# A change to a kernel

A Trainium2 kernel in raw Bass. Each change is traced through the code before it is run; then its result is given, and at the end why.

## The inputs

From the reference program:

~~~python
kernel_name = 'mk_adaln_attn_ffn_d1_seqx_r4_8f3e18'
~~~

The reference program's inputs, by name, type and shape:

~~~text
x: float32 [2, 1024, 256]
itok_Sx32_0_1023: int32 [1024, 32]
condB_uprev: float32 [2]
condB_tauraws: float32 [2]
cond_256: float32 [2, 64]
condB_bn2: float32 [2]
cond_1024: float32 [2, 256]
mask_SxS_bk0: bool [1024, 1024]
mask_Sx32_bk1: bool [1024, 32]
L0_cond_Wq: float32 [256, 256]
L0_cond_bq: float32 [256]
L0_cond_Wk: float32 [256, 256]
L0_cond_bk: float32 [256]
L0_cond_Wv: float32 [256, 256]
L0_cond_bv: float32 [256]
L0_cond_Wo: float32 [256, 256]
L0_cond_bo: float32 [256]
L0_attn_W_kqv: float32 [768, 256]
L0_attn_b_kqv: float32 [768]
L0_attn_W_proj: float32 [256, 256]
L0_attn_b_proj: float32 [256]
L0_cond2_tau_ctx: float32 []
L0_cond2_Wg: float32 [256, 512]
L0_cond2_bg: float32 [256]
L0_cond2_Wn1: float32 [64, 256]
L0_cond2_bn1: float32 [64]
L0_cond2_Wsoma: float32 [256, 256]
L0_cond2_bsoma: float32 [256]
L0_cond2_Wtemp: float32 [256, 256]
L0_cond2_btemp: float32 [256]
L0_cond2_Wout: float32 [256, 256]
L0_cond2_gamma: float32 [256]
L0_cond2_beta: float32 [256]
L0_ffn_router_w: float32 [8, 256]
L0_ffn_rg: float32 [8, 256, 1024]
L0_ffn_ru: float32 [8, 256, 1024]
L0_ffn_rd: float32 [8, 1024, 256]
L0_ffn_sg: float32 [256, 2048]
L0_ffn_su: float32 [256, 2048]
L0_ffn_sd: float32 [2048, 256]
~~~

## The kernel

This version passes the check below. Parts that the changes do not touch are left out, as marked.

~~~python
from contextlib import ExitStack
import concourse.bass as bass
from concourse import mybir
ALU = mybir.AluOpType
ACT = mybir.ActivationFunctionType
AX = mybir.AxisListType
F32 = mybir.dt.float32
BF16 = mybir.dt.bfloat16
U8 = mybir.dt.uint8
I32 = mybir.dt.int32
U32 = mybir.dt.uint32
P = 128
B, S, D, H = 2, 1024, 256, 16
DH = D // H
T = B * S
DC = D // P
NT = S // P
HALF = 512
NH = S // HALF
QUAD = 4
NQ = H // QUAD
# ... lines 22 to 25 left out
SPANS = P // K_SPARSE
SPAN = S // SPANS
# ... lines 28 to 30 left out
PARTS = 3
# ... lines 32 to 40 left out
I_R, I_S = 4 * D, 8 * D
CAP = max(int(1.25 * T / E), 1)
# ... lines 43 to 55 stand in the diff
CHUNKS = T // HALF
TPC = HALF // P
# ... lines 58 to 62 left out
CB = dict(ident=(0, P), neg_qk=(P, P), neg_kq=(2 * P, P), before=(3 * P, P), ones=(4 * P, P), iota=(5 * P, P))
CB_W = 6 * P
JOBS = [(att, b, q) for att, b in ((0, 0), (0, 1), (1, 0), (1, 1)) for q in range(NQ)]
class Signal:
    def __init__(self, handle, keys, step=1):
        self.handle, self.step = handle, step
        self.value = {k: (i + 1) * step for i, k in enumerate(keys)}
        self.total = len(self.value) * step
    def after(self, key):
        return self.handle, self.value[key]
    @property
    def end(self):
        return self.handle, self.total
class Psum:
# ... lines 77 to 80 left out
    def tile(self, key):
        return self.tiles[self.turn[key][0]]
    def filled(self, key):
        i, n = self.turn[key]
        return self.full[i], n + 1
    def emptied(self, key):
        i, n = self.turn[key]
        return self.empty[i], n + 1
# ... lines 89 to 93 left out
    def empty_sem(self, key):
        return self.empty[self.turn[key][0]]
class Waits:
    def __init__(self, engine):
        self.engine, self.known = engine, {}
    def wait_ge(self, mark):
        handle, value = mark
        if value > self.known.get(id(handle), 0):
# ... lines 102 to 113 stand in the diff
        if u[0] in BANKED:
            due = [(wait - 1, part) for wait, part in due]
# ... lines 116 to 122 stand in the diff
    return [("max", n, h, qt, half) for h in range(QUAD) for qt in range(NT) for half in range(NH)
            if not causal or half * HALF < (qt + 1) * P]
def max_width(u):
    _, n, _, qt, half = u
# ... lines 127 to 132 stand in the diff
    for u in items:
        out.append((lo + (hi - lo) * at / total, u))
        at += cost(u)
    return out
def cut(items, share, cost):
    total, at, k = sum(cost(u) for u in items), 0.0, 0
# ... lines 139 to 152 left out
def max_stream(n):
# ... lines 154 to 157 left out
    mine, after = of_job(n + 1), of_job(n + 2)
    if n:
        mine = cut(mine, 1 - LEAD, max_cost)[1]
    after = cut(after, 1 - LEAD, max_cost)[0]
    out = spread(mine, 0, LEAD, max_cost) if mine else []
    if n + 1 < len(JOBS):
        steps = finish(n + 1) + [None] + [("turn", n + 1)]
        out += [(LEAD + k / (QUAD * NT), u) for k, u in enumerate(steps) if u]
    return out + (spread(after, LEAD, 1, max_cost) if after else [])
def piece_units(n, kt):
# ... lines 168 to 187 stand in the diff
        if n + 2 < len(JOBS):
            plan.append(("stack", n + 2))
        values = [("v", att, b, kt) for kt in range(NT)] if q == 0 else []
        if (att, b, q) == (0, 1, 0):
            values.append(("w2load",))
        cost = [250 + S - first_of(att, u // QUAD) for u in range(QUAD * NT)]
        ends = [sum(cost[:u + 1]) / sum(cost) for u in range(QUAD * NT)]
# ... lines 195 to 202 stand in the diff
                plan += values[:2]
                values = values[2:]
# ... lines 205 to 226 stand in the diff
        plan.append(("o", n))
        if q % 2:
            extras += [("num", att, b, q // 2)] + GAP + [("inv", att, b, q // 2)] + GAP + [("times", att, b, q // 2)]
        if (att, b, q) == (1, 0, 0):
            plan.append(("mixload",))
        if (att, b, q) == (1, 0, 1):
# ... lines 233 to 240 stand in the diff
    plan = [("ctx", b)] + products("n1")
    for d in range(ND):
        plan += products("mod", d)
    for mc in range(DC):
# ... lines 245 to 247 left out
    for mc in range(DC):
        plan += products("soma", mc)
    for mc in range(DC):
# ... lines 251 to 258 left out
    plan = []
# ... lines 260 to 263 left out
        for _ in range(STEPS_PER_COLUMN):
# ... lines 265 to 268 left out
    plan = [("mixprep",)] + mix_plan(0)
# ... lines 270 to 298 left out
def build(nc, A, out):
    with ExitStack() as ctx:
        def sem(name):
            return ctx.enter_context(nc.semaphore(name))
        def signal(name, keys, step=1):
            return Signal(sem(name), keys, step)
        def sb(name, shape, dt=F32, scope=None):
            return (scope or ctx).enter_context(nc.sbuf_tensor("sb_" + name, shape, dt))
        def dram(name, shape, dt):
            return nc.dram_tensor(name, shape, dt, kind="Internal").ap()
# ... lines 309 to 311 left out
        count_d = dram("count_qk", [NT, P, S], BF16)
        countT_d = dram("count_kq", [NT, P, S], BF16)
# ... lines 314 to 320 left out
        def of(*kinds):
            return [u for u in PLAN if u[0] in kinds]
# ... lines 323 to 331 left out
                    keys += [("xT", u[1], c) for c in range(DC)]
            return keys
# ... lines 334 to 340 stand in the diff
        for u in TAIL:
            if u[0] == "down" and u[3] == 0:
                acc_keys.append(("acc", u[1], u[2]))
        BK = Psum(bank, [sem(f"bank_full{i}") for i in range(2)], [sem(f"bank_empty{i}") for i in range(2)], bank_uses())
        SC = Psum(wide[:2], [sem(f"wide_full{i}") for i in range(2)], [sem(f"wide_empty{i}") for i in range(2)],
# ... lines 346 to 350 left out
        C = {k: cb[:, a:a + n] for k, (a, n) in CB.items()}
        xT = sb("xT", [P, DC, T])
        weight = sb("weight", [P, NT, S])
# ... lines 354 to 382 left out
        def s1(name, shape, dt=F32):
            return sb(name, shape, dt, ph1)
        w_kqv = s1("w_kqv", [P, DC, 3 * D])
        wo = s1("w_o", [P, DC, D])
        bcol = s1("bias_cols", [P, 6, DC])
# ... lines 388 to 392 left out
        bias = s1("bias", [P, NT, S], BF16)
        prob = s1("prob", [P, N_PROB, S])
        v_aug = s1("v_aug", [P, NT, H, HB])
        o_raw = s1("o_raw", [P, 2, S])
        o_norm = s1("o_norm", [P, DC, S])
# ... lines 398 to 405 stand in the diff
        mrow = s1("mrow", [PARTS * QUAD, 1, S], BF16)
        idx_i = o_raw[:, 0, 0:SPAN].bitcast(I32)
        key_lo, key_hi = o_raw[:, 0, SPAN:2 * SPAN], o_raw[:, 0, 2 * SPAN:3 * SPAN]
# ... lines 409 to 411 left out
        fl = [flags[:, i, :] for i in range(10)]
        counts = prob[:, 0:4, :].rearrange("p a b -> p (a b)").bitcast(BF16).rearrange("p (k q) -> p k q", k=NT)
        hot_hi = bias[:].rearrange("p a b -> p (a b)").rearrange("p (t c) -> p t c", c=SPANS * NT)
        hots = [weight[:, 2 * i:2 * i + 2].rearrange("p a b -> p (a b)").bitcast(BF16)
# ... lines 416 to 430 stand in the diff
            (0, 1): [(o_norm[:, 1, k * HALF:(k + 1) * HALF], *late_parts[k]) for k in range(2)],
        }
        SPLIT[1, 0] = SPLIT[1, 1] = SPLIT[0, 1]
# ... lines 434 to 460 left out
        before = s2("before", [P, B * NT + 1, E], BF16)
# ... lines 462 to 479 left out
        expert_w = [w_slot(0), w_slot(1)]
        load = {k: signal(f"load_{k}", range(n), 16) for k, n in dict(
# ... lines 482 to 499 stand in the diff
        den_in = signal("load_den", [(*u, par) for u in PAIRS for par in range(2)], 16)
        inv_out = signal("store_inverse", PAIRS, 16)
# ... lines 502 to 505 left out
        pvdone = signal("pe_pv", of("pv"))
# ... lines 507 to 521 stand in the diff
        exp2_a = signal("act_exp", [u for u in of("score") if to_pool(*u[1:])])
        weigh_p = signal("pool_weigh", [u[1:] for u in of("score") if to_pool(*u[1:])])
        mix_d = signal("dve_mix", [u for u in of("gated", "inner", "temporal")])
# ... lines 525 to 554 left out
        for u in ATT:
            if u[0] == "score":
                prob_at[u[1:]] = len(prob_use)
                prob_use.append(("score", u[1], u[2] // QUAD))
        def prob_tile(key):
            return prob[:, prob_at[key] % N_PROB, :]
# ... lines 561 to 573 stand in the diff
        def parts_stored(att, b):
            return [parts_done[k].after((att, b, 1, DC - 1, k, PARTS - 1)) for k in range(2)]
# ... lines 576 to 588 left out
        def _(e):
# ... lines 590 to 604 left out
            for o in range(0, SLOTS, P * S * DC // D):
                n = min(P * S * DC // D, SLOTS - o)
                e.dma_start(slots_in[o:o + n, :].rearrange("(p k) n -> p (k n)", p=P),
                            zeros[:, 0:n * D // P]).then_inc(zero_done.handle, 16)
            e.dma_start(slots_out[SLOTS:SLOTS + 1, :], zeros[0:1, 0:D]).then_inc(zero_done.handle, 16)
            w.wait_ge(SC.emptied(COUNTED))
            e.dma_start(countT_d.rearrange("k p q -> p k q"), counts).then_inc(count_kq_done.handle, 16)
            for u in ATT:
                kind = u[0]
                if kind == "third":
# ... lines 615 to 622 stand in the diff
                    n = u[1]
                    att, b, q = JOBS[n]
                    i = n % 3
                    for mark in parts_stored(att, b):
                        w.wait_ge(mark)
# ... lines 628 to 638 left out
                    e.dma_start(stack_q[5 * DH:6 * DH, i].rearrange("d h t -> d (h t)"), one_part(0, 0, 1)).then_inc(sig, 16)
# ... lines 640 to 673 stand in the diff
                    for h in range(QUAD):
                        e.dma_start(stack_q[ROWS:ROWS_M, n % 3, h],
                                    mrow[h * PARTS:(h + 1) * PARTS, 0]).then_inc(mrow_done.handle, 16)
                elif kind == "o":
                    n = u[1]
                    if n >= 2:
                        was = PAIRS[n // 2 - 1]
                        w.wait_ge(num_in.after((*was, 1)))
# ... lines 682 to 684 left out
                elif kind == "num":
                    _, att, b, c = u
                    k = PAIRS.index(u[1:])
                    w.wait_ge(zero_done.end)
                    w.wait_ge(o_out.after(2 * k + 1))
                    if k:
                        w.wait_ge(inv_out.after(PAIRS[k - 1]))
# ... lines 692 to 698 stand in the diff
                        e.dma_start(o_norm[half_rows, c], src[:, 0:DH]).then_inc(num_in.handle, 16)
# ... lines 700 to 728 left out
            for u in TAIL:
# ... lines 730 to 739 left out
                elif kind == "fetch":
# ... lines 741 to 745 left out
                    rows = slots_in[x * CAP:(x + 1) * CAP, :]
# ... lines 747 to 749 left out
                elif kind == "eout":
                    x = u[1]
                    w.wait_ge(PV.emptied(("acc", "e", x)))
                    rows = slots_out[x * CAP:(x + 1) * CAP, :]
# ... lines 754 to 762 left out
        def _(e):
# ... lines 764 to 771 left out
            e.memset(o_norm[:], 0.0).then_inc(zeroed.handle, 1)
            w.wait_ge(zeroed.end)
            w.wait_ge(load["small"].end)
            for att in range(2):
                if att:
                    w.wait_ge(scaled.after("b0"))
                e.tensor_scalar(bcol[:, 2 * att], bcol[:, 2 * att], SCALE, None, ALU.mult).then_inc(scaled.handle, 1)
            w.wait_ge(scaled.after("b1"))
# ... lines 780 to 786 stand in the diff
                elif u[0] == "times":
                    w.wait_ge(num_in.after((*u[1:], 1)))
                    w.wait_ge(inv_in.after(u[1:]))
                    e.tensor_tensor(o_norm[:, u[3]], o_norm[:, u[3]], inv_b, ALU.mult).then_inc(times_p.handle, 1)
                elif u in exp2_a.value:
                    n, kt = u[1], u[2] // QUAD
# ... lines 793 to 822 left out
        def _(e):
# ... lines 824 to 831 left out
            for g in range(GROUPS):
                w.wait_ge(SC.filled(("count", g)))
                e.activation(counts.rearrange("p k (s t) -> p s k t", s=SPANS)[:, :, :, g * GROUP:(g + 1) * GROUP],
                             SC.tile(("count", g))[:].rearrange("p (t s k) -> p s k t", s=SPANS, k=NT),
                             ACT.Copy).then_inc(SC.empty_sem(("count", g)), 1)
            for u in ATT:
                kind = u[0]
                if kind == "product":
                    _, att, b, qk, mc, h = u
                    k = PRODUCTS[att, b].index(u)
                    done_k = parts_done[chain_set(u)]
                    w.wait_ge(scaled.after("b1"))
# ... lines 844 to 862 stand in the diff
                    top, rem, rem2 = (mneg[:, i] for i in range(3))
                    part = mpart[:, n % 2, :, :, k // 2].rearrange("p n h -> p h n")
                    if n >= 2:
                        w.wait_ge(BK.filled(("turn", n - 2)))
# ... lines 867 to 902 stand in the diff
                    first = first_of(JOBS[n][0], v // QUAD)
                    sc, p = SC.tile(u), prob_tile(u[1:])
                    w.wait_ge(SC.filled(u))
# ... lines 906 to 908 left out
                    for mark in prob_vacant(u[1:]):
                        w.wait_ge(mark)
# ... lines 911 to 932 left out
                elif kind == "y":
                    _, b, mc, half = u
# ... lines 935 to 940 left out
                    e.activation(y1[:, mc, half * HALF:(half + 1) * HALF], BK.tile(u)[:], ACT.Identity,
                                 bias=bcol[:, 4, mc:mc + 1]).then_inc(BK.empty_sem(u), 1)
            def act_out(u, dst, fn, bias_):
                h = u[-1]
                w.wait_ge(BK.filled(u))
                e.activation(dst[:, h * HALF:(h + 1) * HALF], BK.tile(u)[0:dst.shape[0]], fn,
                             bias=bias_).then_inc(BK.empty_sem(u), 1)
# ... lines 948 to 1022 left out
        def _(e):
            w = Waits(e)
            w.wait_ge(flag_a.after("exp_u"))
            sf = flag_d.handle
            e.tensor_scalar(fl[2], fl[1], LAMBDA_MAX, None, ALU.mult).then_inc(sf, 1)
            w.wait_ge(flag_d.after("lam"))
            e.tensor_scalar(fl[3], fl[2], SPARSE_THRESHOLD, None, ALU.is_ge).then_inc(sf, 1)
            w.wait_ge(flag_d.after("sparse"))
            e.tensor_scalar(fl[4], fl[3], -1.0, 1.0, ALU.mult, ALU.add).then_inc(sf, 1)
# ... lines 1032 to 1041 stand in the diff
            e.tensor_tensor(fl[9], fl[4], fl[8], ALU.subtract).then_inc(sf, 1)
            si = index_d.handle
            w.wait_ge(load["idx"].end)
            e.tensor_copy(key, idx_i).then_inc(si, 1)
            w.wait_ge(index_d.after("copy"))
            e.tensor_scalar(wrap, key, 0.0, float(S), ALU.is_lt, ALU.mult).then_inc(si, 1)
            w.wait_ge(index_d.after("neg"))
# ... lines 1049 to 1070 left out
            for g in range(GROUPS):
                ts = slice(g * GROUP, (g + 1) * GROUP)
                e.tensor_tensor(hot_hi[:, ts], spans[:].unsqueeze(1).broadcast_to([P, GROUP, SPANS * NT]),
                                hi16[:, ts].unsqueeze(2).broadcast_to([P, GROUP, SPANS * NT]),
                                ALU.is_equal).then_inc(hot_d.handle, 1)
                if g >= len(hots):
                    w.wait_ge(SC.filled(("count", g - len(hots))))
                e.tensor_tensor(hots[g % len(hots)], C["iota"].unsqueeze(1).broadcast_to([P, GROUP, P]),
                                lo16[:, ts].unsqueeze(2).broadcast_to([P, GROUP, P]),
# ... lines 1080 to 1101 stand in the diff
                    n = JOBS.index((att, b, 0))
                    if n:
                        w.wait_ge(pvdone.after(LAST_PV[n - 1]))
                    w.wait_ge(BK.filled(u))
                    e.tensor_tensor(v_aug[:, kt, :, 0:DH], BK.tile(u)[:, 0:D].rearrange("p (h d) -> p h d", h=H),
                                    bv[:, att, :].rearrange("p (h d) -> p h d", h=H),
                                    ALU.add).then_inc(BK.empty_sem(u), 1)
                elif kind == "max":
                    _, n, h, qt, half = u
                    att, b, q = JOBS[n]
                    lo, hi = half * HALF, min((half + 1) * HALF, (qt + 1) * P if att else S)
                    acc = rowmax[:, n % 2, h, qt, half:half + 1]
                    w.wait_ge(const_done.end)
                    if n >= 2:
                        w.wait_ge(top_d.after(("fin", n - 2, 0)))
                    w.wait_ge(BK.filled(u))
# ... lines 1118 to 1126 stand in the diff
                    top, rem, rem2 = (mneg[:, i] for i in range(3))
                    part = [mpart[:, n % 2, :, :, i].rearrange("p n h -> p h n") for i in range(2)]
                    st = top_d.handle
                    if k == 0:
                        for mark in [BK.emptied(v) for v in MAXES[n][-2:]]:
                            w.wait_ge(mark)
# ... lines 1133 to 1140 left out
                    elif k == 2:
                        w.wait_ge(top_a.after(("fin", n, 1)))
                        e.scalar_tensor_tensor(out=rem, in0=top, scalar=-1.0, in1=part[0], op0=ALU.mult,
                                               op1=ALU.subtract).then_inc(st, 1)
                    else:
                        w.wait_ge(top_a.after(("fin", n, 3)))
# ... lines 1147 to 1173 stand in the diff
                    p = prob_tile((n, v))
                    key_ = ("score", n, v)
                    w.wait_ge(exp_a.after(key_))
                    w.wait_ge(weight_d.after((JOBS[n][1], v // QUAD)))
                    for mark in prob_vacant((n, v)):
                        w.wait_ge(mark)
# ... lines 1180 to 1184 left out
                elif kind == "resid":
                    _, b, mc, half = u
# ... lines 1187 to 1191 left out
            for u in TAIL:
# ... lines 1193 to 1226 left out
                elif kind == "gated":
                    _, b, mc = u
# ... lines 1229 to 1400 left out
        def _(e):
# ... lines 1402 to 1411 left out
            for u in ATT:
                kind = u[0]
                if kind == "product":
                    _, att, b, qk, mc, h = u
# ... lines 1416 to 1428 left out
                elif kind == "v":
                    _, att, b, kt = u
                    w.wait_ge(scaled.after(att))
                    if att:
                        src = [y1[:, c] for c in range(DC)]
                        for v in OUTS[0, b][-2:]:
                            w.wait_ge(BK.emptied(v))
                    else:
                        src = [xT[:, c, b * S:(b + 1) * S] for c in range(DC)]
                        w.wait_ge(load[f"x{b}"].end)
                    w.wait_ge(BK.vacant(u))
                    for c in range(DC):
# ... lines 1441 to 1452 stand in the diff
                    causal = JOBS[n][0]
                    lo, hi = half * HALF, min((half + 1) * HALF, (qt + 1) * P if causal else S)
# ... lines 1455 to 1472 left out
                elif kind == "score":
                    _, n, v = u
                    kt, g = divmod(v, QUAD)
                    causal = JOBS[n][0]
                    first = first_of(causal, kt)
# ... lines 1478 to 1481 left out
                    for half in range(NH):
                        lo, hi = max(half * HALF, first), (half + 1) * HALF
# ... lines 1484 to 1491 left out
                elif kind == "pv":
                    _, n, kt, lo, hi = u
# ... lines 1494 to 1504 left out
                elif kind in ("y", "resid"):
                    _, b, mc, half = u
# ... lines 1507 to 1706 left out
    A = {k: nc.dram_tensor(k, v.shape, mybir.dt.from_np(v.dtype), kind="ExternalInput").ap()
         for k, v in arrays.items()}
# ... lines 1709 to 1712 left out
~~~

## The check

Each version is built for the chip and then run in the instruction-level simulator with its race detector on. The run must end, and the outputs must be finite and agree with the reference within bounds. A version can fail by a data race, a semaphore race, a deadlock, NaN or inf, wrong values, a read of memory that it has not written, or a refusal by the build. The simulator fills memory that was never written with NaN and refuses most reads of bytes that still belong to an earlier tile.

## Change 1, to the kernel above

~~~diff
--- before.py
+++ after.py
@@ -43,13 +43,14 @@
 SLOTS = E * CAP
 TILES = [(0, P), (P, P), (2 * P, CAP - 2 * P)]
 PIECE = HALF
-PIECES_AT = (0, 1, 0, 1)
+PIECES_AT = (0, 0, 1, 1)
 LEAD = 0.6
 FIN_STEPS = 6
 STACK_LOADS = 6
 PAUSE = ("pause",)
-GAP = [PAUSE] * 5
-POOL_HEADS = (0, 2)
+GAP = [PAUSE] * 8
+POOL_HEADS = ((0, 2), (0, 1, 2))
+SPLIT_FIRST, SPLIT_AT = (1, 1, 1), (1, 4, 5)
 BANKED = ("product", "v", "max", "turn", "y", "resid")
 STEPS_PER_COLUMN = 2
 COLUMNS_S, COLUMNS_R = I_S // P, I_R // P
@@ -102,12 +103,13 @@
             self.known[id(handle)] = value
             self.engine.wait_ge(handle, value)
 def to_pool(n, u):
-    return JOBS[n][0] == 0 and u % QUAD in POOL_HEADS
+    kt, g = divmod(u, QUAD)
+    return JOBS[n][0] == 0 and g in POOL_HEADS[kt % 2]
 def first_of(att, kt):
     return kt * P if att else 0
 def projection(att, b):
     return [("product", att, b, qk, mc, h) for qk in range(2) for mc in range(DC) for h in range(NH)]
-def with_splits(plan):
+def with_splits(plan, at):
     out, due = [], []
     for u in plan:
         out.append(u)
@@ -116,7 +118,7 @@
             out += [part for wait, part in due if wait == 0]
             due = [(wait, part) for wait, part in due if wait]
         if u[0] == "product":
-            due += [(1, ("second", *u[1:])), (3, ("third", *u[1:]))]
+            due += [(wait, (part, *u[1:])) for wait, part in zip(at, ("second", "middle", "third"))]
     return out + [part for _, part in sorted(due, key=lambda z: z[0])]
 def maxima(n):
     causal = JOBS[n][0] == 1
@@ -127,6 +129,9 @@
     return min((half + 1) * HALF, (qt + 1) * P if JOBS[n][0] else S) - half * HALF
 def finish(n):
     return [("fin", n, k) for k in range(FIN_STEPS)]
+def halves(chains):
+    n = len(chains) // 2
+    return [[z for u in part for z in (u, PAUSE, PAUSE)] for part in (chains[:n], chains[n:])]
 def spread(items, lo, hi, cost):
     total = sum(cost(u) for u in items)
     at, out = 0.0, []
@@ -168,20 +173,21 @@
     first = first_of(JOBS[n][0], kt)
     return [("pv", n, kt, max(lo, first), lo + PIECE) for lo in range(0, S, PIECE) if first < lo + PIECE]
 def attention_plan():
-    first = with_splits(projection(0, 0))
+    first = with_splits(projection(0, 0), SPLIT_FIRST)
     plan = [("stack", 0)]
     steps = maxima(0)
     for t in range(NT):
-        plan += [("kb_load", 0, t), ("kb", 0, t), steps.pop(0), steps.pop(0)]
+        plan += [("turn_count", t), ("kb", 0, t), steps.pop(0), steps.pop(0)]
     plan.append(("stack", 1))
     made = 0
     for k, f in enumerate(steps):
         plan.append(f)
         if k % 6 == 5 and made < NT:
-            plan += [("kw_load", 0, made), ("kw", 0, made)]
+            plan += [("kw_load", 0, made), ("kw", 0, made), ("kw_sum", 0, made)]
             made += 1
     plan += finish(0) + [("turn", 0)]
-    extras = projection(0, 1)
+    extras, more = halves(projection(0, 1))
+    late = []
     for n, (att, b, q) in enumerate(JOBS):
         causal = att == 1
         next_weights = (att, b, q) == (0, 0, NQ - 1)
@@ -195,8 +201,8 @@
         steps = [(0.9 * k / len(extras), 0, k, f) for k, f in enumerate(extras)]
         steps += [(at, 1, k, f) for k, (at, f) in enumerate(max_stream(n))]
         steps = [(at, f) for at, _, _, f in sorted(steps)]
-        extras = []
-        waiting, fresh, late = [], None, None
+        extras, more = more, []
+        waiting, fresh = [], None
         for u in range(QUAD * NT + 1):
             kt, g = divmod(u, QUAD)
             if u:
@@ -205,22 +211,22 @@
             if g == 0:
                 plan += waiting
                 waiting = []
+            while steps and (u >= QUAD * NT or steps[0][0] < ends[u]):
+                plan.append(steps.pop(0)[1])
             if u < QUAD * NT:
                 plan.append(("score", n, u))
-            while steps and (u >= QUAD * NT or steps[0][0] < ends[u]):
-                plan.append(steps.pop(0)[1])
             if fresh is not None:
                 if not causal and not to_pool(n, fresh):
                     plan.append(("weigh", n, fresh))
                 if fresh % QUAD == QUAD - 1:
                     waiting += piece_units(n, fresh // QUAD)
                     if next_weights:
-                        late = fresh // QUAD
-                        plan.append(("kw_load", 1, late))
+                        t = fresh // QUAD
+                        late += [(n, u, ("kw_load", 1, t)), (n, u + 3, ("kw", 1, t)), (n, u + 5, ("kw_sum", 1, t))]
+                        late.sort()
             fresh = u if u < QUAD * NT else None
-            if late is not None and (g == 3 or u == QUAD * NT):
-                plan.append(("kw", 1, late))
-                late = None
+            while late and (n - late[0][0]) * QUAD * NT + u >= late[0][1]:
+                plan.append(late.pop(0)[2])
             k = PIECES_AT[g] if u < QUAD * NT else len(waiting)
             plan += waiting[:k]
             waiting = waiting[k:]
@@ -233,8 +239,11 @@
             plan.append(("woload",))
         if q == NQ - 1:
             outs = [("y" if att == 0 else "resid", b, mc, half) for mc in range(DC) for half in range(NH)]
-            extras += GAP + outs + (projection(1, b) if att == 0 else [])
-    return first + with_splits([u for u in plan + extras if u != PAUSE])
+            extras += GAP + outs
+            if att == 0:
+                one, more = halves(projection(1, b))
+                extras += one
+    return first + with_splits([u for u in plan + extras if u != PAUSE], SPLIT_AT)
 def mix_plan(b):
     def products(name, *key):
         return [(name, b, *key, h) for h in range(NH)]
@@ -334,7 +343,7 @@
         def score_uses():
             keys = [("count", g) for g in range(GROUPS)]
             for u in PLAN:
-                if u[0] in ("score", "gu") or (u[0] == "kb_load" and u[1] == 0):
+                if u[0] in ("score", "gu") or u[0] == "turn_count":
                     keys.append(u)
             return keys
         acc_keys = [("job", n) for n in range(len(JOBS))]
@@ -398,8 +407,8 @@
         y1 = s1("y_prior", [P, DC, S])
         den = s1("den", [P, S * 2 * QUAD // P])
         tab = s1("tables", [P, 2, S], BF16)
-        tab8 = s1("tables8", [P, 2, S], U8)
-        lo16, hi16 = (y1[:, i, 0:SPAN // 2].bitcast(BF16) for i in range(2))
+        junk = s1("junk", [P, 2, HALF], BF16)
+        lo16, hi16 = (y1[:, i, S - SPAN // 2:S].bitcast(BF16) for i in range(2))
         rowmax = s1("rowmax", [P, 2, QUAD, NT, 2])
         mneg = s1("mneg", [P, 3, QUAD, NT])
         mpart = s1("mpart", [P, 2, NT, QUAD, PARTS], BF16)
@@ -416,15 +425,15 @@
                 .rearrange("p (t r) -> p t r", r=P) for i in range(NT // 2)]
         one = v_aug[:, 0, 0, DH:DH + 1]
         count_row = [prob[:, 6, i * HALF:(i + 1) * HALF].bitcast(BF16) for i in range(2)]
-        spare = y1[:, 0, :]
-        tab_w = (spare[:, 0:HALF].bitcast(BF16), spare[:, HALF:HALF + S // 4].bitcast(U8))
+        listed_w = [y1[:, i, 0:HALF].bitcast(BF16) for i in range(2)]
+        prior_w = [y1[:, i, HALF:HALF + S // 4].bitcast(U8) for i in range(2)]
         inv_b = o_raw[:, 0, :]
         idle = [stack_q[:, 2].rearrange("p h t -> p (h t)"),
                 prob[:, 4:6].rearrange("p a t -> p (a t)").bitcast(BF16)]
         tabs = tab[:].rearrange("p a t -> p (a t)")
-        tabs8 = tab8[:].rearrange("p a t -> p (a t)").bitcast(BF16)
-        late_parts = [tuple(tabs[:, j * HALF:(j + 1) * HALF] for j in range(PARTS)),
-                      (tabs[:, 3 * HALF:4 * HALF], tabs8[:, 0:HALF], tabs8[:, HALF:2 * HALF])]
+        first = o_norm[:, 0].bitcast(BF16)
+        late_parts = [(first[:, 2 * k * HALF:(2 * k + 1) * HALF], first[:, (2 * k + 1) * HALF:(2 * k + 2) * HALF],
+                       tabs[:, k * HALF:(k + 1) * HALF]) for k in range(2)]
         SPLIT = {
             (0, 0): [(z[:, 0:2 * HALF].bitcast(F32), *(z[:, (2 + j) * HALF:(3 + j) * HALF] for j in range(PARTS)))
                      for z in idle],
@@ -482,18 +491,16 @@
             cb=1, idx=3, cf=1, x0=1, x1=1, w1=1, w2=1, wo=1, small=3, mix=13, wproj=1, sg=1, su=1, sd=1).items()}
         zero_done = signal("zero_slots", range(4), 16)
         count_kq_done = signal("count_kq_stored", range(1), 16)
-        count_qk_done = signal("count_qk_stored", range(NT), 16)
+        count_qk_done = [signal(f"count_qk_stored{k}", range(k, NT, 2), 16) for k in range(2)]
         parts_done = [signal(f"parts_store{k}", [(*u[1:], p) for u in of("third") if (u[4] * NH + u[5]) % 2 == k
                                                  for p in range(PARTS)], 16) for k in range(2)]
         stack_in = [signal(f"load_stack{k}", [(u[1], j) for u in of("stack") if u[1] % 3 == k
                                             for j in range(STACK_LOADS)], 16)
                     for k in range(3)]
         mrow_done = signal("store_mrow", [(u[1], h) for u in of("turn") for h in range(QUAD)], 16)
-        tab_keys = [u for u in of("kb_load", "kw_load") if u[0] == "kb_load" or u[1] == 0]
-        TAB = {u: i % 2 for i, u in enumerate(tab_keys)}
-        tab_in = [signal(f"load_tables{k}", [(u, j) for u in tab_keys if TAB[u] == k for j in range(1 + (u[1] == 1))], 16)
-                  for k in range(2)]
-        tab_w_in = signal("load_weight_tables", [(u, j) for u in of("kw_load") if u[1] == 1 for j in range(2)], 16)
+        tab_in = [signal(f"load_tables{k}", [u for u in of("kb_load") if u[2] % 2 == k], 16) for k in range(2)]
+        prior_in = [signal(f"load_prior{k}", [u for u in of("kw_load") if u[2] % 2 == k], 16) for k in range(2)]
+        listed_in = [signal(f"load_listed{k}", [u for u in of("kw_load") if u[1] and u[2] % 2 == k], 16) for k in range(2)]
         PAIRS = [u[1:] for u in of("num")]
         o_out = signal("store_o", range(len(JOBS)), 16)
         num_in = signal("load_num", [(*u, par) for u in PAIRS for par in range(2)], 16)
@@ -507,15 +514,15 @@
         const_done = signal("pool_const", ["ones", 0, 1, 2, "rowmax"])
         zeroed = signal("pool_zero", ["slots"])
         flag_a = signal("act_flag", ["exp_u", "exp_lam"])
-        flag_d = signal("dve_flag", ["lam", "sparse", "dense", "neg", "cap", "lam_dense", "minus", "keep", "rest"])
+        flag_d = signal("dve_flag", ["lam", "sparse", "dense", "neg", "cap", "keep", "rest"])
         index_d = signal("dve_index", ["copy", "neg", "wrap", "clamp"] + list(range(1, NT)) +
                          ["lo", "listed", "far", "hi", "lo16", "hi16"])
         hot_d = signal("dve_onehot", [(g, k) for g in range(GROUPS) for k in ("hi", "lo")])
-        tables_a = signal("act_tables", of("kb", "kw"))
-        bias_d = signal("dve_bias", [(u[1], u[2], k) for u in of("kb") for k in ("unlisted", "sum")])
-        weight_d = signal("dve_weight", [u[1:] for u in of("kw")])
-        split_d = signal("dve_split", of("third"))
-        split_a = signal("act_split", of("product", "second"))
+        tables_a = signal("act_tables", of("kw"))
+        bias_d = signal("dve_bias", [u[1:] for u in of("kb")])
+        weight_d = signal("dve_weight", [u[1:] for u in of("kw_sum")])
+        split_p = signal("pool_split", of("second", "third"))
+        split_a = signal("act_split", of("middle"))
         top_d = signal("dve_top", [u for u in of("fin") if u[2] % 2 == 0])
         top_a = signal("act_top", [u for u in of("fin") if u[2] % 2])
         exp_a = signal("act_exp_wide", [u for u in of("score") if JOBS[u[1]][0] == 0 and not to_pool(*u[1:])])
@@ -561,13 +568,15 @@
         def prob_vacant(key):
             i = prob_at[key] - N_PROB
             if i < 0:
-                return [count_qk_done.end, count_kq_done.end, weight_d.after((0, NT - 1))] + parts_stored(0, 0)
+                return [z.end for z in count_qk_done] + [count_kq_done.end, weight_d.after((0, NT - 1))] + parts_stored(0, 0)
             _, n, kt = prob_use[i]
             return [pvdone.after(LAST_OF_KT[n, kt])]
         OUTS = {(att, b): [u for u in of("resid" if att else "y") if u[1] == b] for att in range(2) for b in range(B)}
         PRODUCTS = {(att, b): [u for u in of("product") if u[1:3] == (att, b)] for att in range(2) for b in range(B)}
         MAXES = {n: [u for u in of("max") if u[1] == n] for n in range(len(JOBS))}
         TOKS = of("tok")
+        IN_JUNK = {u: i for i, u in enumerate([u for u in of("max") if JOBS[u[1]][0] == 0])}
+        JUNKED = list(IN_JUNK)
         COUNTED = ("count", GROUPS - 1)
         def chain_set(u):
             return (u[4] * NH + u[5]) % 2
@@ -615,8 +624,8 @@
                     _, att, b, qk, mc, h = u
                     k = chain_set(u)
                     for part, buf in enumerate(SPLIT[att, b][k][1:]):
-                        w.wait_ge((split_a.after(("product", *u[1:])), split_a.after(("second", *u[1:])),
-                                   split_d.after(u))[part])
+                        w.wait_ge((BK.emptied(("product", *u[1:])), split_a.after(("middle", *u[1:])),
+                                   split_p.after(u))[part])
                         dst = parts[att, b, qk, part, :, mc * H // DC:(mc + 1) * H // DC, h * HALF:(h + 1) * HALF]
                         e.dma_start(dst.rearrange("d h t -> h d t"), buf).then_inc(parts_done[k].handle, 16)
                 elif kind == "stack":
@@ -640,34 +649,31 @@
                     e.dma_start(stack_k[0:3 * DH, i].rearrange("d h t -> d (h t)"), one_part(1, 0, 3)).then_inc(sig, 16)
                     e.dma_start(stack_k[3 * DH:5 * DH, i].rearrange("d h t -> d (h t)"), one_part(1, 1, 2)).then_inc(sig, 16)
                     e.dma_start(stack_k[5 * DH:6 * DH, i].rearrange("d h t -> d (h t)"), one_part(1, 2, 1)).then_inc(sig, 16)
-                elif kind in ("kb_load", "kw_load") and u in TAB:
+                elif kind == "turn_count":
+                    t = u[1]
+                    w.wait_ge(SC.emptied(u))
+                    e.dma_start(count_d[t], count_row[t % 2]).then_inc(count_qk_done[t % 2].handle, 16)
+                elif kind == "kb_load":
                     _, b, t = u
-                    i = TAB[u]
-                    before_ = [v for v in tab_keys if TAB[v] == i]
-                    k = before_.index(u)
-                    if k:
-                        was = before_[k - 1]
-                        w.wait_ge(bias_d.after((was[1], was[2], "sum")) if was[0] == "kb_load"
-                                  else weight_d.after(was[1:]))
-                    if b:
-                        for mark in parts_stored(0, 1):
-                            w.wait_ge(mark)
-                    rows = slice(t * P, (t + 1) * P)
-                    e.dma_start(tab8[:, i, :], A["prior" if kind == "kb_load" else "priorT"].bitcast(U8)[rows, :]
-                                ).then_inc(tab_in[i].handle, 16)
-                    if b:
-                        w.wait_ge(count_qk_done.end)
-                        e.dma_start(tab[:, i, :], count_d[t]).then_inc(tab_in[i].handle, 16)
-                    elif kind == "kb_load":
-                        w.wait_ge(SC.emptied(u))
-                        e.dma_start(count_d[t], count_row[t % 2]).then_inc(count_qk_done.handle, 16)
+                    for mark in parts_stored(0, 1):
+                        w.wait_ge(mark)
+                    for z in count_qk_done:
+                        w.wait_ge(z.end)
+                    if t >= 2:
+                        w.wait_ge(bias_d.after((b, t - 2)))
+                    e.dma_start(tab[:, t % 2, :], count_d[t]).then_inc(tab_in[t % 2].handle, 16)
                 elif kind == "kw_load":
                     _, b, t = u
-                    if t:
-                        w.wait_ge(weight_d.after((b, t - 1)))
-                    e.dma_start(tab_w[1], A["priorT"].bitcast(U8)[t * P:(t + 1) * P, :]).then_inc(tab_w_in.handle, 16)
-                    w.wait_ge(count_kq_done.end)
-                    e.dma_start(tab_w[0], countT_d[t]).then_inc(tab_w_in.handle, 16)
+                    w.wait_ge(hot_d.end)
+                    if t >= 2:
+                        w.wait_ge(weight_d.after((b, t - 2)))
+                    elif b:
+                        w.wait_ge(weight_d.after((0, NT - 2 + t)))
+                    e.dma_start(prior_w[t % 2], A["priorT"].bitcast(U8)[t * P:(t + 1) * P, :]
+                                ).then_inc(prior_in[t % 2].handle, 16)
+                    if b:
+                        w.wait_ge(count_kq_done.end)
+                        e.dma_start(listed_w[t % 2], countT_d[t]).then_inc(listed_in[t % 2].handle, 16)
                 elif kind == "turn":
                     n = u[1]
                     w.wait_ge(BK.emptied(u))
@@ -692,7 +698,7 @@
                     if k >= DC:
                         w.wait_ge(BK.filled(OUTS[PAIRS[k - DC][0:2]][-1]))
                     if c and (att, b) != (1, 1):
-                        w.wait_ge(split_d.after(("third", *PRODUCTS[((0, 1), (1, 0), (1, 1))[k // DC]][-1][1:])))
+                        w.wait_ge(split_p.after(("third", *PRODUCTS[((0, 1), (1, 0), (1, 1))[k // DC]][-1][1:])))
                     for par in range(2):
                         src = o_d[par].rearrange("(h r) t -> h r t", r=HB)
                         half_rows = slice(par * P // 2, (par + 1) * P // 2)
@@ -780,7 +786,15 @@
             w.wait_ge(load["w1"].end)
             e.tensor_scalar(w_kqv[:, :, 0:D], w_kqv[:, :, 0:D], SCALE, None, ALU.mult).then_inc(scaled.handle, 1)
             for u in ATT:
-                if u[0] == "w2load":
+                if u[0] == "second":
+                    val, hi, mid, lo = SPLIT[u[1], u[2]][chain_set(u)]
+                    w.wait_ge(BK.emptied(("product", *u[1:])))
+                    e.tensor_tensor(val, val, hi, ALU.subtract).then_inc(split_p.handle, 1)
+                elif u[0] == "third":
+                    val, hi, mid, lo = SPLIT[u[1], u[2]][chain_set(u)]
+                    w.wait_ge(split_a.after(("middle", *u[1:])))
+                    e.tensor_tensor(lo, val, mid, ALU.subtract).then_inc(split_p.handle, 1)
+                elif u[0] == "w2load":
                     w.wait_ge(load["w2"].end)
                     e.tensor_scalar(w_kqv[:, :, D:2 * D], w_kqv[:, :, D:2 * D], SCALE, None,
                                     ALU.mult).then_inc(scaled.handle, 1)
@@ -844,19 +858,22 @@
                     if k >= 2:
                         w.wait_ge(done_k.after((*PRODUCTS[att, b][k - 2][1:], PARTS - 1)))
                     elif (att, b) == (0, 1):
-                        w.wait_ge(bias_d.after((0, NT - 1, "sum")))
-                        w.wait_ge(weight_d.after((0, NT - 1)))
+                        w.wait_ge(zero_done.end)
                     elif (att, b) == (1, 0):
-                        w.wait_ge(bias_d.after((1, NT - 1, "sum")))
+                        w.wait_ge(bias_d.after((1, NT - 1)))
+                        w.wait_ge(BK.filled(OUTS[0, 0][-1]))
                     elif (att, b) == (1, 1):
                         w.wait_ge(done_k.after((1, 0, 1, DC - 1, chain_set(u), PARTS - 1)))
+                        w.wait_ge(BK.filled(OUTS[0, 1][-1]))
                     w.wait_ge(BK.filled(u))
-                    e.activation(SPLIT[att, b][chain_set(u)][1], BK.tile(u)[:], ACT.Identity,
-                                 bias=bcol[:, 2 * att + qk, mc:mc + 1]).then_inc(split_a.handle, 1)
-                elif kind == "second":
+                    val, hi, mid, lo = SPLIT[att, b][chain_set(u)]
+                    e.activation(val, BK.tile(u)[:], ACT.Identity, bias=bcol[:, 2 * att + qk, mc:mc + 1])
+                    e.activation(hi, BK.tile(u)[:], ACT.Identity,
+                                 bias=bcol[:, 2 * att + qk, mc:mc + 1]).then_inc(BK.empty_sem(u), 1)
+                elif kind == "middle":
                     _, att, b, *_ = u
                     val, hi, mid, lo = SPLIT[att, b][chain_set(u)]
-                    w.wait_ge(BK.emptied(("product", *u[1:])))
+                    w.wait_ge(split_p.after(("second", *u[1:])))
                     e.activation(mid, val, ACT.Copy).then_inc(split_a.handle, 1)
                 elif kind == "fin" and u[2] % 2:
                     _, n, k = u
@@ -867,36 +884,24 @@
                     w.wait_ge(top_d.after(("fin", n, k - 1)))
                     e.activation(part, (top, rem, rem2)[k // 2], ACT.Copy,
                                  scale=-1.0 if k == 1 else 1.0).then_inc(top_a.handle, 1)
-                elif kind == "kb_load" and u[1] == 0:
-                    t = u[2]
+                elif kind == "turn_count":
+                    t = u[1]
                     w.wait_ge(SC.filled(u))
                     if t >= 2:
-                        w.wait_ge(count_qk_done.after(t - 2))
-                        w.wait_ge(bias_d.after((0, t - 2, "unlisted")))
+                        w.wait_ge(count_qk_done[t % 2].after(t - 2))
+                        w.wait_ge(bias_d.after((0, t - 2)))
                     e.activation(count_row[t % 2], SC.tile(u)[:, 0:HALF].bitcast(BF16),
                                  ACT.Copy).then_inc(SC.empty_sem(u), 1)
-                elif kind == "kb":
-                    _, b, t = u
-                    i = TAB["kb_load", b, t]
-                    w.wait_ge(tab_in[i].after((("kb_load", b, t), 1 if b else 0)))
-                    w.wait_ge(flag_d.after("rest"))
-                    w.wait_ge(BK.emptied(MAXES[NQ - 1][-1]) if b else SC.filled(COUNTED))
-                    e.activation(bias[:, t, :], tab8[:, i, :], ACT.Identity, bias=fl[6][:, b:b + 1],
-                                 scale=fl[7][:, b:b + 1]).then_inc(tables_a.handle, 1)
                 elif kind == "kw":
                     _, b, t = u
+                    w.wait_ge(prior_in[t % 2].after(("kw_load", b, t)))
+                    w.wait_ge(flag_d.after("rest"))
                     if b:
-                        w.wait_ge(tab_w_in.after((("kw_load", b, t), 1)))
                         for v in range(QUAD * t, QUAD * (t + 1)):
                             w.wait_ge(unit_ready(NQ - 1, v))
-                        t8 = tab_w[1]
                     else:
-                        i = TAB["kw_load", b, t]
-                        w.wait_ge(tab_in[i].after((("kw_load", b, t), 0)))
                         w.wait_ge(SC.filled(COUNTED))
-                        t8 = tab8[:, i, :]
-                    w.wait_ge(flag_d.after("rest"))
-                    e.activation(weight[:, t, :], t8, ACT.Identity, bias=fl[8][:, b:b + 1],
+                    e.activation(weight[:, t, :], prior_w[t % 2], ACT.Identity, bias=fl[8][:, b:b + 1],
                                  scale=fl[9][:, b:b + 1]).then_inc(tables_a.handle, 1)
                 elif kind == "score":
                     _, n, v = u
@@ -1032,10 +1037,6 @@
             w.wait_ge(flag_d.after("dense"))
             e.tensor_scalar(fl[5], fl[3], NEG, None, ALU.mult).then_inc(sf, 1)
             e.tensor_scalar(fl[2], fl[2], SPARSE_THRESHOLD, None, ALU.min).then_inc(sf, 1)
-            w.wait_ge(flag_d.after("cap"))
-            e.tensor_tensor(fl[7], fl[2], fl[4], ALU.mult).then_inc(sf, 1)
-            w.wait_ge(flag_d.after("lam_dense"))
-            e.tensor_scalar(fl[6], fl[7], -1.0, None, ALU.mult).then_inc(sf, 1)
             w.wait_ge(flag_a.after("exp_lam"))
             e.tensor_tensor(fl[8], fl[1], fl[4], ALU.mult).then_inc(sf, 1)
             w.wait_ge(flag_d.after("keep"))
@@ -1080,22 +1081,7 @@
                                 ALU.is_equal).then_inc(hot_d.handle, 1)
             for u in ATT:
                 kind = u[0]
-                if kind == "second":
-                    _, att, b, qk, mc, h = u
-                    val, hi, mid, lo = SPLIT[att, b][chain_set(u)]
-                    made = ("product", *u[1:])
-                    if (att, b) == (0, 1):
-                        w.wait_ge(zero_done.end)
-                    elif att:
-                        w.wait_ge(BK.filled(OUTS[0, b][-1]))
-                    w.wait_ge(split_a.after(made))
-                    e.scalar_tensor_tensor(out=val, in0=BK.tile(made)[:], scalar=bcol[:, 2 * att + qk, mc:mc + 1], in1=hi,
-                                           op0=ALU.add, op1=ALU.subtract).then_inc(BK.empty_sem(made), 1)
-                elif kind == "third":
-                    val, hi, mid, lo = SPLIT[u[1], u[2]][chain_set(u)]
-                    w.wait_ge(split_a.after(("second", *u[1:])))
-                    e.tensor_tensor(lo, val, mid, ALU.subtract).then_inc(split_d.handle, 1)
-                elif kind == "v":
+                if kind == "v":
                     _, att, b, kt = u
                     w.wait_ge(const_done.end)
                     w.wait_ge(load["small"].end)
@@ -1118,9 +1104,12 @@
                     if att:
                         e.tensor_reduce(acc, BK.tile(u)[:, 0:hi - lo], AX.X, ALU.max).then_inc(BK.empty_sem(u), 1)
                     else:
-                        w.wait_ge(bias_d.after((b, qt, "sum")))
+                        w.wait_ge(bias_d.after((b, qt)))
+                        i = IN_JUNK[u]
+                        if i >= 2:
+                            w.wait_ge(BK.emptied(JUNKED[i - 2]))
                         e.tensor_tensor_reduce(
-                            out=BK.tile(u)[:], in0=BK.tile(u)[:], in1=bias[:, qt, lo:hi], scale=1.0, scalar=-3e38,
+                            out=junk[:, i % 2], in0=BK.tile(u)[:], in1=bias[:, qt, lo:hi], scale=1.0, scalar=-3e38,
                             op0=ALU.add, op1=ALU.max, accum_out=acc).then_inc(BK.empty_sem(u), 1)
                 elif kind == "fin" and u[2] % 2 == 0:
                     _, n, k = u
@@ -1147,27 +1136,22 @@
                         e.tensor_tensor(rem2, rem, part[1], ALU.subtract).then_inc(st, 1)
                 elif kind == "kb":
                     _, b, t = u
-                    i = TAB["kb_load", b, t]
-                    o, tmp = bias[:, t, :], tab[:, i, :]
                     if b:
-                        w.wait_ge(tab_in[i].after((("kb_load", b, t), 1)))
-                        n_in = tmp
+                        w.wait_ge(tab_in[t % 2].after(("kb_load", b, t)))
+                        w.wait_ge(BK.emptied(MAXES[NQ - 1][-1]))
                     else:
-                        w.wait_ge(SC.emptied(("kb_load", 0, t)))
-                        n_in = count_row[t % 2]
-                    e.tensor_scalar(tmp, n_in, 0.0, fl[5][:, b:b + 1], ALU.is_equal, ALU.mult).then_inc(bias_d.handle, 1)
-                    w.wait_ge(tables_a.after(u))
-                    w.wait_ge(bias_d.after((b, t, "unlisted")))
-                    e.tensor_tensor(o, o, tmp, ALU.add).then_inc(bias_d.handle, 1)
-                elif kind == "kw":
+                        w.wait_ge(SC.emptied(("turn_count", t)))
+                        w.wait_ge(SC.filled(COUNTED))
+                    e.tensor_scalar(bias[:, t, :], tab[:, t % 2, :] if b else count_row[t % 2], 0.0, fl[5][:, b:b + 1],
+                                    ALU.is_equal, ALU.mult).then_inc(bias_d.handle, 1)
+                elif kind == "kw_sum":
                     _, b, t = u
                     o = weight[:, t, :]
-                    w.wait_ge(tables_a.after(u))
-                    n_in = counts[:, t, :]
+                    w.wait_ge(tables_a.after(("kw", b, t)))
                     if b:
-                        w.wait_ge(tab_w_in.after((("kw_load", b, t), 1)))
-                        n_in = tab_w[0]
-                    e.scalar_tensor_tensor(out=o, in0=n_in, scalar=fl[3][:, b:b + 1], in1=o, op0=ALU.mult,
+                        w.wait_ge(listed_in[t % 2].after(("kw_load", b, t)))
+                    e.scalar_tensor_tensor(out=o, in0=listed_w[t % 2] if b else counts[:, t, :],
+                                           scalar=fl[3][:, b:b + 1], in1=o, op0=ALU.mult,
                                            op1=ALU.add).then_inc(weight_d.handle, 1)
                 elif kind == "weigh":
                     _, n, v = u
@@ -1441,12 +1425,12 @@
                         i = e.matmul(BK.tile(u)[:, 0:D], src[c][:, kt * P:(kt + 1) * P], w_kqv[:, c, 2 * D:3 * D],
                                      start=(c == 0), stop=(c == DC - 1))
                     i.then_inc(BK.full_sem(u), 1)
-                elif kind == "kb_load" and u[1] == 0:
+                elif kind == "turn_count":
                     turned = SC.tile(u)[:, 0:HALF].bitcast(BF16)
                     w.wait_ge(SC.emptied(COUNTED))
                     w.wait_ge(SC.vacant(u))
                     for kb in range(NT):
-                        i = e.transpose(turned[:, kb * P:(kb + 1) * P], counts[:, kb, u[2] * P:(u[2] + 1) * P], C["ident"])
+                        i = e.transpose(turned[:, kb * P:(kb + 1) * P], counts[:, kb, u[1] * P:(u[1] + 1) * P], C["ident"])
                     i.then_inc(SC.full_sem(u), 1)
                 elif kind == "max":
                     _, n, h, qt, half = u
~~~

### Trace

1. Hunks in order.
- Constants: `PIECES_AT`, `GAP`, `POOL_HEADS` by `kt` parity, `SPLIT_FIRST`, `SPLIT_AT`.
- `to_pool`: three heads go to GpSimd on odd `kt`.
- `with_splits`: three follow-ups, "second", "middle", "third".
- `halves`: a projection in two parts.
- Plan: "turn_count", "kw_sum", `extras, more`, steps before "score", `late` as a sorted list.
- `score_uses`: "turn_count" takes the SC slot of "kb_load" 0.
- Buffers: `tab8` out, `junk` in; `lo16`, `hi16` move within `y1`; `listed_w`, `prior_w` in `y1`; `late_parts` take `hi`, `mid` from `o_norm[:, 0]`, `lo` from `tab`.
- Signals: `count_qk_done` doubled, `tab_in`, `prior_in`, `listed_in`, shorter `flag_d`, `tables_a`, `bias_d`, `weight_d`, `split_p`, `split_a`, `IN_JUNK`.
- Sync queue: waits of "third"; new "turn_count", "kb_load", "kw_load"; "num" waits `split_p`.
- GpSimd: "second", "third".
- ScalarE: "product" writes `val` and `hi`; "middle"; "turn_count"; "kb" removed; "kw" reads `prior_w`.
- VectorE: `fl[6]`, `fl[7]`, "second", "third" removed; "max" writes `junk`; new "kb", "kw_sum".
- TensorE: "turn_count" with `u[1]`.

2. Legality and space. GpSimd's `tensor_tensor(val, val, hi)` and `(lo, val, mid)` touch SBUF only; the PSUM read moved to ScalarE, as the Trainium skill's "PSUM — Partial Sum Buffer" requires, since GpSimd has no PSUM access. `junk` is 2×512×2 = 2048 bytes, equal to `tab8`. Nothing is refused here.

3. `flag_d`. Seven keys; increments: `fl[2]`, `fl[3]`, `fl[4]`, `fl[5]`, `fl[2]` min, `fl[8]`, `fl[9]`: seven. Removed with the block: waits on "cap" and "lam_dense". The capped `fl[2]` now has no printed reader. VectorE "kb" reads `fl[5]` ("neg", value 4); the kept wait on "keep" (6) comes earlier on the same engine and covers it.

4. `y1` layout, fp32 columns. `listed_w` 0:512, `prior_w` 512:768, `lo16`/`hi16` from 1024 − `SPAN`/2. With `SPAN` at most 512 these are disjoint; `K_SPARSE` is left out. "kw_load" waits `hot_d.end` in any case, which follows every read of `lo16` and `hi16`. Reload of slot `t % 2`: t=2 waits `weight_d.after((0, 0))`, which follows `tables_a` "kw"; (1,0) waits (0,6), (1,1) waits (0,7). Both buffers are released in time.

5. Late weights. In job 3, `fresh` = 4t+3 is seen at u = 4t+4: load at 4t+4, "kw" at 4t+7, "kw_sum" at 4t+9. For t=7: 32, 35, 37, so "kw" (1,7) falls at u=3 and "kw_sum" at u=5 of job 4. Job 4 first weighs `kt`=7 near u=29, under `weight_d.after((1, 7))`. Does "y" (0,…) overwrite `y1` before "kw_sum" (1,7) reads `listed_w[1]`? Extras of job 4: "num", 8 pauses, "inv", 8, "times", 8, then the outs at k=27 of 43, position 0.565, u≈18. On ScalarE "y" follows scores of job 4 from u=12 on, whose `prob_vacant` waits pass through "pv" and VectorE "weigh" steps issued after "kw_sum". Lines 935 to 940 are left out. The chain is plausible and no fault shows.

6. Split chain. "product" issues two activations with the increment on the second; the Trainium skill's "PSUM — Partial Sum Buffer" calls the ScalarE queue strict FIFO, and the two outputs are disjoint. "second" waits `BK.emptied`, "middle" waits `split_p`, "third" waits `split_a`. Product k waits the last store of k−2, which the sync queue issues at "third" of k−2. Is a cycle possible on ScalarE? With `SPLIT_FIRST` all three follow after product k+1, before k+2. With `SPLIT_AT`, "middle" is due four banked units later; the pauses are stripped after positions are fixed, so spacing is 3×0.9/len. For job 0: 12 extras, spacing 0.075, so k to k+2 spans 0.15. The max stream has 64 units per job (26 per 0.4 after `LEAD`; about 38 over 0.6 later, all 64 in job 0): roughly nine or more banked units between. In job 4 spacing is 0.063, twice that 0.126, positions 0.65 to 0.84, about eight maxima. Job 7 feeds on causal maxima of job 9: 48 units, 40 % over 0.4, but projection (1,1) runs in jobs 8 and 9; job 8 has `after` from job 10, about 19 over 0.4, six in 0.126, plus product k+1. Four suffice for "middle". The cycle does not close.

7. New use of `o_norm[:, 0]`. `first` is [P, 2048] bf16; set 0 uses 0:512 and 512:1024, set 1 the rest. Writers: ScalarE `hi`, `mid`. Readers: GpSimd and the store DMAs of "third". The other writer is "num" with c=0: `e.dma_start(o_norm[half_rows, c], …)`. Its guard reads `if c and (att, b) != (1, 1)`, so c=0 does not wait for the split. Before the change only `o_norm[:, 1]` held split data.

8. Run "num" (0,0,0). It is queued after job 1 and heads the extras of job 2, k=0. Projection (0,1) now runs its second half in job 1, positions 0 to 0.675; the last product's "third" lands five banked units later, still in job 1. The waits of "num": `zero_done.end`, `o_out.after(1)`, and no others at k=0, c=0. The last stores of `hi` and `mid` read `o_norm[:, 0]` and increment `parts_done`. The Trainium skill's "DMA: Bandwidth & Descriptors" states that only the completion semaphore orders DMAs. Does the sync queue wait on `parts_done` in between? "stack" n waits `parts_stored(att, b)` of its job; "stack" 3 at the head of job 1 waits (0,0) only; "stack" 4 heads job 2, before any step, and waits `parts_stored(0, 1)`, the last products of both sets. It precedes "num" on the same queue. This closes it.

9. Later pairs. Projection (1,0) runs in jobs 4 and 5; "stack" 8 heads job 6, before "num" (0,1,0). Projection (1,1) runs in jobs 8 and 9; "stack" 12 heads job 10, before "num" (1,0,0). First products wait `BK.filled(OUTS[0, b][-1])`, after TensorE has read `o_norm`. In job 4 "num" (0,0,1) precedes those. For c=1 the `split_p` wait stays. `tab`: "kb_load" waits `parts_stored(0, 1)`; product (1,0) waits `bias_d.after((1, 7))`. All ordered.

10. Counts and `junk`. `count_qk_done[k]` alternates, and ScalarE waits t−2 before reusing `count_row`, so one DMA per semaphore is in flight. `listed_in` and `prior_in` are guarded by `weight_d` t−2. `junk` reuse waits `BK.emptied(JUNKED[i - 2])`. Skipped `Waits` are harmless.

11. Values. `bias` loses the λ·prior term. It fed only the row maximum in the printed lines, while `weight` carries the prior; a shifted maximum cancels in the normalisation. `val − hi`, then `− mid`, equals the old split. Whether "score" reads `bias` is left out.

12. Weighing. No printed line yields a certain fault. The riskiest new access is the c=0 "num" write into `o_norm[:, 0]`, closed by `for mark in parts_stored(att, b): w.wait_ge(mark)` in "stack". Next come the `y1` reuse of step 5 and the spacing of step 6. A pass is forecast, with a race as the remaining risk.

Verdict before the run: it passes the check (chance of passing: 62 in 100).

### Result

The version passed the check. It also gave the right result on a Trainium2 chip.

## Why change 1 passed

A near version failed with a semaphore race:

~~~text
SemaphoreRace: Activation (I-1605) waits for semaphore $125 count_qk_stored >= 16, which can be met by SP (I-126) (incremented it to 16) and also by SP (I-128) (incremented it to 32): on hardware the wait may pass after either.
~~~

From that version to this one:

~~~diff
--- before.py
+++ after.py
@@ -492,5 +492,5 @@
         zero_done = signal("zero_slots", range(4), 16)
         count_kq_done = signal("count_kq_stored", range(1), 16)
-        count_qk_done = signal("count_qk_stored", range(NT), 16)
+        count_qk_done = [signal(f"count_qk_stored{k}", range(k, NT, 2), 16) for k in range(2)]
         parts_done = [signal(f"parts_store{k}", [(*u[1:], p) for u in of("third") if (u[4] * NH + u[5]) % 2 == k
                                                  for p in range(PARTS)], 16) for k in range(2)]
@@ -569,5 +569,5 @@
             i = prob_at[key] - N_PROB
             if i < 0:
-                return [count_qk_done.end, count_kq_done.end, weight_d.after((0, NT - 1))] + parts_stored(0, 0)
+                return [z.end for z in count_qk_done] + [count_kq_done.end, weight_d.after((0, NT - 1))] + parts_stored(0, 0)
             _, n, kt = prob_use[i]
             return [pvdone.after(LAST_OF_KT[n, kt])]
@@ -653,10 +653,11 @@
                     t = u[1]
                     w.wait_ge(SC.emptied(u))
-                    e.dma_start(count_d[t], count_row[t % 2]).then_inc(count_qk_done.handle, 16)
+                    e.dma_start(count_d[t], count_row[t % 2]).then_inc(count_qk_done[t % 2].handle, 16)
                 elif kind == "kb_load":
                     _, b, t = u
                     for mark in parts_stored(0, 1):
                         w.wait_ge(mark)
-                    w.wait_ge(count_qk_done.end)
+                    for z in count_qk_done:
+                        w.wait_ge(z.end)
                     if t >= 2:
                         w.wait_ge(bias_d.after((b, t - 2)))
@@ -888,5 +889,5 @@
                     w.wait_ge(SC.filled(u))
                     if t >= 2:
-                        w.wait_ge(count_qk_done.after(t - 2))
+                        w.wait_ge(count_qk_done[t % 2].after(t - 2))
                         w.wait_ge(bias_d.after((0, t - 2)))
                     e.activation(count_row[t % 2], SC.tile(u)[:, 0:HALF].bitcast(BF16),
~~~

The weakest place was the new sync-queue step "turn_count", which stores `count_row[t % 2]` into `count_d[t]`. It waits only on `SC.emptied(u)`, so the stores for t=0 and t=1 can be in flight together.

In the near version both stores increment one `count_qk_stored`. ScalarE's wait at t=2, `count_qk_done.after(t - 2)`, asks for 16, the value in the message. I-126 and I-128 are likely those two stores. If the wait passes early, ScalarE overwrites `count_row[0]` while its store still reads it; that corruption was not run.

The rule comes from the Trainium skill's "DMA: Bandwidth & Descriptors": two DMAs in flight on one semaphore can fill each other's count, so it gives each slot in flight its own semaphore. The message agrees.

Here `count_qk_done[t % 2]` follows the slot. From t=2 on, the store for t waits on `SC.emptied`, which ScalarE raises only after `count_qk_done[t % 2].after(t - 2)`. Each semaphore therefore has one store in flight and counts 16, 32, 48, 64.

The kernel before the change also shared one semaphore. For t≥2 the table load waited on `bias_d.after((was[1], was[2], "sum"))`, and ScalarE's "kb" waited on `tab_in[i]`, a load issued on that queue after the store for t−1. That chain left with `tab8`.

The trace in hindsight. The forecast was right, though the last step ranked the wrong access first. Step 10 decided it: "`count_qk_done[k]` alternates, and ScalarE waits t−2", so one DMA per semaphore is in flight. Step 12 left this out of its ranking.

Step 6 has two false numbers, both for job 0:
- "Spacing 0.075" is 0.9/12, the step of one entry. `halves` puts two pauses after each product, so by the step's own formula, 3×0.9/12, products are 0.225 apart, as step 8's "0 to 0.675" has it.
- "k to k+2 spans 0.15" is therefore 0.45. The wider span only adds banked units, so the conclusion that the cycle does not close stands.

Step 7 calls "num" the other writer of `o_norm[:, 0]`, but GpSimd's opening memset and its "times" write it too; "times" waits for "num" through `num_in`.

Steps 4, 5 and 11 rested on left-out lines: `K_SPARSE`, the waits of "y", the reads of "score". The simulator pass and the chip's right result settle them for these inputs.

To carry over. When a change removes waits around DMAs that alternate between two buffers and share one semaphore, check whether an increment that an intermediate wait does not count is ordered neither after that wait nor after the increments it counts, while no earlier wait of the waiting engine already covers the counted ones. If so, give each buffer its own semaphore or restore an ordering wait.
